# A change to a kernel

A Trainium2 kernel in raw Bass for eight cores. Each change is traced through the code before it is run; then its result is given, and at the end why.

## The inputs

From the reference program:

~~~python
kernel_name = 'mk_prb_d1_jaxref_1024_aeea22'
def setup_inputs(seed: int = 0):
    np.random.seed(seed)
    _w = jnp.asarray
    def _L0_attn_setup():
        import jax, jax.numpy as jnp
        import numpy as np
        NUM_HEADS = 16
        ENCODER_DIM = 1024
        HEAD_DIM = ENCODER_DIM // NUM_HEADS
        BATCH, SEQ_LEN = (2, 2048)
        def alibi_slopes(num_heads):
            x = (2.0 ** 8) ** (1.0 / num_heads)
            return jnp.asarray([1.0 / x ** (i + 1) for i in range(num_heads)], dtype=jnp.float32)
        key = jax.random.key(seed)
        ks = jax.random.split(key, 9)
        d = ENCODER_DIM
        s = 0.02
        return {'inputs': jax.random.normal(ks[0], (BATCH, SEQ_LEN, d), dtype=jnp.float32), 'Wq': jax.random.normal(ks[1], (d, d), dtype=jnp.float32) * s, 'bq': jax.random.normal(ks[2], (d,), dtype=jnp.float32) * s, 'Wk': jax.random.normal(ks[3], (d, d), dtype=jnp.float32) * s, 'bk': jax.random.normal(ks[4], (d,), dtype=jnp.float32) * s, 'Wv': jax.random.normal(ks[5], (d, d), dtype=jnp.float32) * s, 'bv': jax.random.normal(ks[6], (d,), dtype=jnp.float32) * s, 'Wo': jax.random.normal(ks[7], (d, d), dtype=jnp.float32) * s, 'bo': jax.random.normal(ks[8], (d,), dtype=jnp.float32) * s}
    _L0_attn_in = _L0_attn_setup()
    def _L0_ffn_setup():
        import jax, jax.numpy as jnp
        import numpy as np
        D_IN, D_HID = (1024, 4096)
        def _ternary(key, shape):
            return jax.random.randint(key, shape, -1, 2).astype(jnp.float32)
        def _tlin(x, w, s):
            return jnp.einsum('bsi,oi->bso', x, w) * s
        key = jax.random.key(seed)
        ks = jax.random.split(key, 12)
        inv = lambda fan: 1.0 / np.sqrt(fan).astype(np.float32)
        return {'x': jax.random.normal(ks[0], (4, 2048, D_IN), dtype=jnp.float32), 'w1_w': _ternary(ks[1], (D_HID, D_IN)), 'w1_s': jax.random.uniform(ks[2], (D_HID,), dtype=jnp.float32) * inv(D_IN), 'w2_w': _ternary(ks[3], (D_HID, D_IN)), 'w2_s': jax.random.uniform(ks[4], (D_HID,), dtype=jnp.float32) * inv(D_IN), 'h1_w': _ternary(ks[5], (D_HID, D_HID)), 'h1_s': jax.random.uniform(ks[6], (D_HID,), dtype=jnp.float32) * inv(D_HID), 'h2_w': _ternary(ks[7], (D_HID, D_HID)), 'h2_s': jax.random.uniform(ks[8], (D_HID,), dtype=jnp.float32) * inv(D_HID), 'w3_w': _ternary(ks[9], (D_IN, D_HID)), 'w3_s': jax.random.uniform(ks[10], (D_IN,), dtype=jnp.float32) * inv(D_HID)}
    _L0_ffn_in = _L0_ffn_setup()
    _d = {
        "L0_attn_inputs": _L0_attn_in["inputs"],
        "L0_attn_Wq": _L0_attn_in["Wq"],
        "L0_attn_bq": _L0_attn_in["bq"],
        "L0_attn_Wk": _L0_attn_in["Wk"],
        "L0_attn_bk": _L0_attn_in["bk"],
        "L0_attn_Wv": _L0_attn_in["Wv"],
        "L0_attn_bv": _L0_attn_in["bv"],
        "L0_attn_Wo": _L0_attn_in["Wo"],
        "L0_attn_bo": _L0_attn_in["bo"],
        "L0_ffn_w1_w": _L0_ffn_in["w1_w"],
        "L0_ffn_w1_s": _L0_ffn_in["w1_s"],
        "L0_ffn_w2_w": _L0_ffn_in["w2_w"],
        "L0_ffn_w2_s": _L0_ffn_in["w2_s"],
        "L0_ffn_h1_w": _L0_ffn_in["h1_w"],
        "L0_ffn_h1_s": _L0_ffn_in["h1_s"],
        "L0_ffn_h2_w": _L0_ffn_in["h2_w"],
        "L0_ffn_h2_s": _L0_ffn_in["h2_s"],
        "L0_ffn_w3_w": _L0_ffn_in["w3_w"],
        "L0_ffn_w3_s": _L0_ffn_in["w3_s"],
    }
    _x0 = _d["L0_attn_inputs"]
    _d["L0_attn_inputs"] = jax.random.normal(jax.random.fold_in(jax.random.key(seed), 1), (4, 4096, 1024), dtype=_x0.dtype)
    del _x0
    return _d
~~~

## The kernel

This version passes the check below. Parts that the changes do not touch are left out, as marked.

~~~python
import math
from contextlib import ExitStack
import numpy as np
import concourse.bass as bass
import concourse.mybir as mybir
from concourse.bass_utils import run_bass_kernel_spmd
F32 = mybir.dt.float32
BF16 = mybir.dt.bfloat16
AF = mybir.ActivationFunctionType
ALU = mybir.AluOpType
B, S, E, H, D = 4, 4096, 1024, 16, 64
DH, QC, NKT = 4096, 2048, 32
THRESH = 64.0
EPS = 1e-5
_xb = (2.0 ** 8) ** (1.0 / H)
SLOPES32 = [float(np.float32(1.0 / _xb ** (i + 1))) for i in range(H)]
def _kt0(h):
    lo = 3968.0 - THRESH / SLOPES32[h]
    return 0 if lo <= 0 else min(NKT - 1, int(math.ceil(lo / 128.0)))
KT0 = [_kt0(h) for h in range(H)]
NP = H // 2
PK0 = [min(KT0[2 * P], KT0[2 * P + 1]) for P in range(NP)]
P0 = [min(P for P in range(NP) if PK0[P] <= kt) for kt in range(NKT)]
KOFF = [sum(NKT - PK0[p] for p in range(P)) * 128 for P in range(NP)]
NPT = sum(NKT - k for k in PK0)
VOFF = [sum(NP - P0[k] for k in range(kt)) * 192 for kt in range(NKT)]
PAIR_ORDER = [7, 0, 6, 1, 5, 2, 4, 3]
BASE = 16512
XN_AT, V_AT, K_AT, Q_AT, TAB_AT = 0, 65536, 116224, 150016, 182784
DYN_AT = TAB_AT + 3840
HN = [342, 342, 340]
TOK = [0, 684, 1368]
A_SZ = 16 * 342 * 2
P0_AT = 65792
P1_AT = P0_AT + 4 * A_SZ
C_AT = P1_AT + 4 * A_SZ
SLOT_OF = [i % 7 if i < 14 else (i - 14) % 3 for i in range(NKT)]
SLOT_NEXT = [next((j for j in range(i + 1, NKT) if SLOT_OF[j] == SLOT_OF[i]), None) for i in range(NKT)]
SLOT_USE = [sum(SLOT_OF[j] == SLOT_OF[i] for j in range(i + 1)) for i in range(NKT)]
def v_units(kt, hf):
    pa = max(P0[kt], 4 * hf)
    return [("V", kt, pa, 4 * hf + 4)] if pa < 4 * hf + 4 else []
def k_units(c, hf):
    return [("K", P, c, 0) for P in range(4 * hf + 3, 4 * hf - 1, -1) if PK0[P] < 4 * c + 4]
def tile_units(kt):
    u = v_units(kt, 1) + v_units(kt, 0)
    return u + k_units(kt // 4, 1) + k_units(kt // 4, 0) if kt % 4 == 0 else u
AFTER = [[] for _ in range(NKT)]
# ... lines 49 to 55 left out
UNITS = [u for a in AFTER for u in a]
UNIT0 = [sum(len(a) for a in AFTER[:i]) for i in range(NKT)]
NU = len(UNITS)
V_DONE = {kt: max(n for n, u in enumerate(UNITS) if u[0] == "V" and u[1] == kt) + 1 for kt in range(NKT)}
BATCHES = [[(qc, P, k) for k in range(kt, min(kt + 2, NKT))]
           for qc in range(4) for P in PAIR_ORDER for kt in range(PK0[P], NKT, 2)]
NB = len(BATCHES)
def sides(P, kt):
    return [s for s in (0, 1) if kt >= KT0[2 * P + s]]
N0 = {}
_n = 0
for _b in BATCHES:
    for _ev in _b:
        N0[_ev] = _n
        _n += len(sides(_ev[1], _ev[2]))
NS = _n
GROUP = {(qc, P): qc * NP + k for qc in range(4) for k, P in enumerate(PAIR_ORDER)}
G_END = {GROUP[qc, P]: N0[qc, P, NKT - 1] + len(sides(P, NKT - 1)) for qc in range(4) for P in range(NP)}
G_OF = {GROUP[k]: k for k in GROUP}
def attention_order():
    steps, fill = {}, []
    pend, done = [], 0
    ffn = [(k, u) for u in range(128) for k in ("w1", "w2")]
    todo, count, urgent = 0, {}, []
    for b in range(NB + 1):
        items = BATCHES[b - 1] if b else []
        for i in range(3):
            if i == 1 and urgent:
                pass
            if i < len(items):
                qc, P, kt = items[i]
                at = steps.setdefault((b, i), [])
                if kt == NKT - 1:
                    while len(pend) >= 2:
                        at.append(pend[0].pop(0))
                        if not pend[0]:
                            pend.pop(0)
                            done += 1
                            if done % NP == 0:
                                count[done // NP - 1] = 6
                    at.append(("end", GROUP[qc, P]))
                    pend.append([(s, GROUP[qc, P]) for s in range(8)])
                if pend:
                    at.append(pend[0].pop(0))
                    if not pend[0]:
                        pend.pop(0)
                        done += 1
                        if done % NP == 0:
                            count[done // NP - 1] = 6
                for q in list(count):
                    count[q] -= 1
                    if count[q] == 0:
                        del count[q]
                        urgent += [("wo", 8 * q + fo) for fo in range(8)]
        if b < NB:
            if urgent:
                fill.append(urgent.pop(0))
            else:
                fill.append(ffn[todo])
                todo += 1
    rest = [s for g in pend for s in g]
    fill += ffn[todo:] + urgent + [("wo", 24 + fo) for fo in range(8)]
    return steps, rest, fill
STEPS, STEPS_LEFT, FILL = attention_order()
NF = len(FILL)
FIDX = {t: f for f, t in enumerate(FILL)}
F_BANKS = [[6, 7][f % 2] if f < NB else [6, 7, 0, 1, 2, 5][(f - NB) % 6] for f in range(NF)]
F_LAST = {bk: max(f for f in range(NF) if F_BANKS[f] == bk) for bk in (0, 1, 2, 5, 6, 7)}
F_PREV = [max([g for g in range(f) if F_BANKS[g] == F_BANKS[f]], default=None) for f in range(NF)]
def store_pieces(tc):
    got = []
    for p in range(3):
        a, b = max(tc * 512, TOK[p]), min(tc * 512 + 512, TOK[p] + 2 * HN[p])
        if a < b:
            got.append((p, a, b))
    return got
def u_of(u):
    return u // 2, 2 * (u // 64) + u % 2
HO_CNT = [sum(len(store_pieces(u_of(v)[1])) for v in range(u % 3, u + 1, 3)) for u in range(128)]
HO_END = [[HO_CNT[max(v for v in range(64 * T + 64) if v % 3 == k)] for k in range(3)] for T in range(2)]
def ac_of(w):
    return w % 2 if w < 24 else w - 24
AC_CNT = [sum(ac_of(v) == ac_of(w) for v in range(w + 1)) for w in range(32)]
USES, USE_OF = [], {}
_c = ["C0", "C1", "C2"]
for _p in range(3):
    for _s, _ring, _m in ((0, _c + ["E0", "E1"], 32), (1, [_c[2], _c[0], _c[1], "F0"], 32),
                          (2, [_c[2], _c[0], _c[1], "G0", "G1"], 8)):
        for _k in range(_m):
# ... lines 145 to 147 left out
USE_K = {USE_OF[k]: k for k in USE_OF}
USE_CNT = [sum(USES[v][3] == USES[u][3] for v in range(u + 1)) for u in range(len(USES))]
USE_PREV = [max([v for v in range(u) if USES[v][3] == USES[u][3]], default=None) for u in range(len(USES))]
PRODUCTS = ["h11", "h21", "t4", "t2", "t3", "t1", "h22"]
C11, U2, U3, C21, U4, C22, C12 = range(7)
FREES = [None, C11, C21, U2, U3, C22, C12]
SUM_OF = {3: 2, 4: 3, 5: 1, 6: 4}
def build_nc():
    nc = bass.Bass("TRN2", target_bir_lowering=False)
    es = ExitStack()
    xk = nc.dram_tensor("xk", [NKT, 128, E], F32, kind="ExternalInput").ap()
    xT = nc.dram_tensor("xT", [8, 128, QC], F32, kind="ExternalInput").ap()
    WD = {n: nc.dram_tensor(n, [E, E], F32, kind="ExternalInput").ap() for n in ("Wq", "Wk", "Wv", "Wo")}
    cvec = nc.dram_tensor("cvec", [128, 200], F32, kind="ExternalInput").ap()
    w12 = nc.dram_tensor("w12", [32, 128, 2, 8, 128], F32, kind="ExternalInput").ap()
    h1sl = nc.dram_tensor("h1sl", [32, 128, 32, 128], F32, kind="ExternalInput").ap()
    h2sl = nc.dram_tensor("h2sl", [32, 128, 32, 128], F32, kind="ExternalInput").ap()
    w3sl = nc.dram_tensor("w3sl", [8, 128, 32, 128], F32, kind="ExternalInput").ap()
    out = nc.dram_tensor("out", [8, 128, QC], F32, kind="ExternalOutput").ap()
    h_d = nc.dram_tensor("h_d", [3, 128, 32, 684], BF16, kind="Internal").ap()
    w3_d = nc.dram_tensor("w3_d", [8, 128, 32, 128], BF16, kind="Internal").ap()
    acc_d = nc.dram_tensor("acc_d", [8, 128, QC], F32, kind="Internal").ap()
    nc.alloc_sbuf_tensor("arena", [128, 106368], BF16)
    def sb(name, shape, dt, at):
        return nc.alloc_sbuf_tensor_at(name, shape, dt, offset=BASE + at).ap()
    XN = sb("XN", [128, 2, 2, 8, 1024], BF16, XN_AT)
    V = sb("V", [128, NPT * 192], BF16, V_AT)
    K = sb("K", [128, NPT * 128], BF16, K_AT)
    Q = sb("Q", [128, 4, 8, 512], BF16, Q_AT)
    Wk = sb("Wk", [128, 8, 1024], BF16, Q_AT)
    Wv = sb("Wv", [128, 8, 1024], BF16, Q_AT + 16384)
    cv = sb("cv", [128, 200], F32, TAB_AT)
    p2 = sb("p2", [128, 512], F32, TAB_AT + 800)
    ws = sb("ws", [128, 64], F32, TAB_AT + 2848)
    idb = sb("idb", [128, 128], BF16, TAB_AT + 3104)
    st = sb("st", [128, 4, 16], F32, TAB_AT + 3360)
    eps = sb("eps", [128, 1], F32, TAB_AT + 3616)
    xin = [sb(f"xin{i}", [128, 1024], F32, DYN_AT + 4096 * i if i < 3 else V_AT + 2304 + 4096 * (i - 3))
           for i in range(7)]
    xnb = [sb(f"xnb{i}", [128, 1024], BF16, DYN_AT + 12288 + 2048 * i if i < 2 else V_AT) for i in range(3)]
    idf = sb("idf", [128, 128], F32, DYN_AT + 24576)
    XV = [sb(f"XV{i}", [128, 8, 128], BF16, DYN_AT + 16384 + 2048 * i) for i in range(4)]
    Wq = sb("Wq", [128, 8, 1024], BF16, 49152)
    eT = [sb(f"eT{i}", [128, 512], BF16, DYN_AT + 1024 * i if i < 6 else 47104 + 1024 * (i - 6)) for i in range(8)]
    CA = [sb(f"CA{i}", [128, 512], F32, DYN_AT + 6144 + 4096 * i) for i in range(2)]
    CB = [sb(f"CB{i}", [128, 512], F32, DYN_AT + 8192 + 4096 * i) for i in range(2)]
    DN = sb("DN", [128, 512], F32, 45056)
    TH = [sb(f"TH{i}", [128, 512], F32, DYN_AT + 14336 + 2048 * i) for i in range(2)]
    HO = [sb(f"HO{i}", [128, 512], BF16, DYN_AT + 18432 + 1024 * i) for i in range(3)]
    AC = [sb(f"AC{i}", [128, 512], F32, DYN_AT + 21504 + 2048 * i if i < 2 else 32768 + 2048 * (i - 2))
# ... lines 198 to 200 left out
    A = {k: sb("A" + k, [128, 16, 342], BF16, A_SZ * i if i < 6 else DYN_AT + 11008)
         for i, k in enumerate(("h11", "h21", "h22", "t1", "t2", "t3", "t4"))}
    HP = sb("HP", [128, 32, 684], BF16, P0_AT)
    HQ = sb("HQ", [128, 32, 684], BF16, P1_AT)
    SLOT = {n: sb("W" + n, [128, 32, 128], BF16, at) for n, at in (
        ("C0", C_AT), ("C1", C_AT + 8192), ("C2", C_AT + 16384), ("E0", 131072), ("E1", 139264),
        ("F0", P0_AT), ("G0", 0), ("G1", 8192))}
    BS = [sb(f"BS{i}", [128, 16, 128], BF16, at) for i, at in enumerate(
        [DYN_AT + 11008 + A_SZ, C_AT + 24576] + [P0_AT + 8192 + 4096 * i for i in range(6)])]
    G = [[sb(f"G{k}{i}", [128, 2, 342], F32, DYN_AT + 2752 * (2 * k + i)) for i in range(2)] for k in range(2)]
    TF = [[sb(f"TF{k}{i}", [128, 342], F32, P1_AT + 1376 * (2 * k + i)) for i in range(2)] for k in range(2)]
    R = {k: sb("R" + k, [128, 342], F32, DYN_AT + 1376 * i)
         for i, k in enumerate(("p1", "u2", "u3", "c11", "c12", "c21", "c22"))}
    UO = [sb(f"UO{i}", [128, 2, 342], F32, 16384 + 5504 * i) for i in range(3)]
    XO = [sb(f"XO{i}", [128, 2, 342], F32, 16384 + 5504 * i + 2752) for i in range(3)]
    PS2 = [nc.alloc_psum_tensor(f"PS{i}", [128, 1024], F32).ap() for i in range(4)]
    BK = [PS2[i // 2][:, (i % 2) * 512:(i % 2 + 1) * 512] for i in range(8)]
    def sem(n):
        return es.enter_context(nc.semaphore(n))
# ... lines 220 to 235 left out
    s_tr, s_ev, s_xv, s_u, s_ue = sem("s_tr"), sem("s_ev"), sem("s_xv"), sem("s_u"), sem("s_ue")
    s_tab, s_ones = sem("s_tab"), sem("s_ones")
    s_q, s_qa, s_qd = sem("s_q"), sem("s_qa"), sem("s_qd")
    s_qk, s_exp, s_av, s_ca, s_cb = sem("s_qk"), sem("s_exp"), sem("s_av"), sem("s_ca"), sem("s_cb")
    s_dn, s_rd, s_nm, s_ctx = sem("s_dn"), sem("s_rd"), sem("s_nm"), sem("s_ctx")
# ... lines 241 to 244 left out
    one2 = float(np.frombuffer(np.uint32(0x3F803F80).tobytes(), np.float32)[0])
    ones = V.bitcast(F32).rearrange("p (t c) -> p t c", c=96)[:, :, 32:64]
    def own(d, qc):
        return XN[:, 0, qc // 2, d, (qc % 2) * 512:(qc % 2 + 1) * 512]
    def xn_at(kt):
        c0 = (kt % 16) * 64
        return XN[:, :, kt // 16, :, c0:c0 + 64]
    def halves(pp, n):
        return PS2[pp].rearrange("p (h c) -> p h c", h=2)[:, :, 0:n]
    def unit_bank(n):
        return 3 + n % 5
    def q_evict_count(m, par):
        return sum(PAIR_ORDER[v % 8] % 2 == par for v in range(m + 1))
    Q_LAST = {unit_bank(NU + m): m for m in range(27, 32)}
    def quarters(p, j):
        r1, r2 = [SLOT[USES[USE_OF[p, 1, 2 * j + i]][3]] for i in range(2)]
        return r1[:, 0:16, :], r1[:, 16:32, :], r2[:, 0:16, :], r2[:, 16:32, :]
    def arrived(e, u):
        e.wait_ge(l_use[USES[u][3]], 16 * USE_CNT[u])
    def tensor_program(e):
# ... lines 265 to 295 left out
        def q_evicted(m):
            if PAIR_ORDER[m % 8] % 2 == 0:
                e.wait_ge(s_qa, q_evict_count(m, 0))
            else:
                e.wait_ge(s_qd, q_evict_count(m, 1))
# ... lines 301 to 311 left out
        def fill(f, lo, hi):
            kind, k = FILL[f]
            bank = BK[F_BANKS[f]]
            if lo == 0:
                if F_PREV[f] is not None:
                    e.wait_ge(s_fd, F_PREV[f] + 1)
                elif F_BANKS[f] > 5:
                    q_evicted(Q_LAST[F_BANKS[f]])
                if kind == "w1" and k % 2 == 0:
                    e.wait_ge(l_w12[k // 2 % 3], 16 * (k // 6 + 1))
                if kind == "wo" and k % 8 == 0:
                    e.wait_ge(l_wo, 16)
                    e.wait_ge(s_ctx, k + 8)
            for i in range(lo, hi):
                if kind == "wo":
                    qc, fo = k // 8, k % 8
                    t = e.matmul(bank, Wo[:, i, fo * 128:(fo + 1) * 128], Q[:, qc, i, :], start=(i == 0), stop=(i == 7))
                else:
                    j, tc = u_of(k)
                    t = e.matmul(bank, W12[j % 3][:, 0 if kind == "w1" else 1, i, :], own(i, tc),
                                 start=(i == 0), stop=(i == 7))
            if hi == 8:
                t.then_inc(s_f, 1)
        def scores(qc, P, kt):
# ... lines 336 to 339 left out
            if n >= 4:
                e.wait_ge(s_exp, n + len(sides(P, kt)) - 4)
            elif n == 2:
                q_evicted(Q_LAST[5])
            for k, s in enumerate(sides(P, kt)):
                e.matmul(BK[[0, 1, 2, 5][(n + k) % 4]], K[64 * s:64 * s + 64, ko:ko + 128],
                         Q[64 * s:64 * s + 64, qc, P, :], start=True, stop=True,
                         tile_position=(64 * s, 0)).then_inc(s_qk, 1)
        def values(qc, P, kt):
            n, g = N0[qc, P, kt], GROUP[qc, P]
            for k, s in enumerate(sides(P, kt)):
                first = kt == KT0[2 * P + s]
                e.wait_ge(s_exp, n + k + 1)
                if first and g:
                    e.wait_ge((s_ca, s_cb)[s], g)
                elif first:
                    q_evicted(Q_LAST[3 + s])
                vo = VOFF[kt] + (P - P0[kt]) * 192 + 64 * s
                e.matmul(BK[3 + s], V[:, vo:vo + 128], eT[(n + k) % 8][:, :], start=first,
                         stop=(kt == NKT - 1)).then_inc(s_av, 1)
        e.wait_ge(s_ones, 4)
        e.wait_ge(s_ue, NU)
        for b in range(NB + 1):
            prev = BATCHES[b - 1] if b else []
# ... lines 364 to 373 left out
            if b < NB:
                fill(b, 6, 8)
        e.wait_ge(s_exp, NS)
        for f in range(NB, NF):
            fill(f, 0, 8)
        for p in range(3):
            n = HN[p]
            for k in range(32):
                u, pp = USE_OF[p, 0, k], k % 4
                W = SLOT[USES[u][3]]
# ... lines 384 to 401 left out
            def bank_of(j, r):
                return BK[(7 * j + r) % 8]
            def bank_empty(j, r):
                q = 7 * j + r
                if q < 8:
                    e.wait_ge(s_g1, 32 * p + 29 + q // 2)
                elif (q - 8) % 7 == 0:
                    e.wait_ge(s_p1, 16 * p + (q - 8) // 7 + 1)
                else:
                    e.wait_ge(s_cm, 112 * p + (q - 8) // 7 * 7 + FREES[(q - 8) % 7] + 1)
            def product(j, r, W, lo, hi):
                for c in range(lo, hi):
                    m = e.matmul(bank_of(j, r)[:, 0:n], W[:, c, :], A[PRODUCTS[r]][:, c, 0:n],
                                 start=(c == 0), stop=(c == 15))
                if hi == 16:
                    m.then_inc(s_pr, 1)
# ... lines 418 to 441 left out
            for i in range(8):
                u, pp = USE_OF[p, 2, i], i % 4
                W = SLOT[USES[u][3]]
# ... lines 445 to 461 left out
    def scalar_program(e):
        def deviation(i):
            s = st[:, i % 4, :]
            e.wait_ge(s_ag, i + 1)
            e.activation(s[:, 14:15], s[:, 13:14], AF.Sqrt, bias=eps[:, 0:1], scale=1.0).then_inc(s_sd, 1)
# ... lines 467 to 469 left out
        for i in range(NKT):
            if i + 3 < NKT:
                deviation(i + 3)
            e.wait_ge(s_tr, i + 1)
            e.copy(xn_at(31 - i).rearrange("p h d r -> p d h r"),
                   BK[i % 2].bitcast(BF16).rearrange("p (d h r) -> p d h r", h=2, r=64)).then_inc(s_ev, 1)
            for n, (kind, a, b, c) in enumerate(AFTER[i], UNIT0[i]):
                bank = BK[unit_bank(n)]
                e.wait_ge(s_u, n + 1)
                if kind == "V":
                    kt, pa, m = a, b, c - b
                    vo = VOFF[kt] + (pa - P0[kt]) * 192
                    e.copy(V[:, vo:vo + m * 192].rearrange("p (m s r) -> p m s r", s=3, r=64)[:, :, 0:3:2, :],
                           bank[:, 0:m * 128].rearrange("p (m s r) -> p m s r", s=2, r=64)).then_inc(s_ue, 1)
                else:
# ... lines 485 to 487 left out
                    e.activation(K[:, ko:ko + w].rearrange("p (t h r) -> p h t r", h=2, r=64),
                                 bank[:, 0:w].rearrange("p (h t r) -> p h t r", h=2, r=64), AF.Identity,
                                 bias=cv[:, P:P + 1], scale=1.0).then_inc(s_ue, 1)
        e.wait_ge(s_u, NU)
        for m in range(32):
# ... lines 493 to 497 left out
        def gate(f):
            kind, k = FILL[f]
            if kind == "w1":
                j, tc = u_of(k)
                e.wait_ge(s_f, f + 1)
                if k >= 2:
                    e.wait_ge(s_fd, FIDX["w2", k - 2] + 1)
                e.activation(TH[k % 2][:, :], BK[F_BANKS[f]], AF.Tanh, bias=0.0,
                             scale=ws[:, j % 32:j % 32 + 1]).then_inc(s_th, 1)
        e.wait_ge(s_q, 32)
        e.wait_ge(s_tab, 1)
        for b in range(NB + 1):
            if b < NB:
                for qc, P, kt in BATCHES[b]:
                    n = N0[qc, P, kt]
                    for k, s in enumerate(sides(P, kt)):
                        h = 2 * P + s
                        e.wait_ge(s_qk, n + k + 1)
                        e.activation(eT[(n + k) % 8][:, :], BK[[0, 1, 2, 5][(n + k) % 4]], AF.Exp,
                                     bias=p2[:, h * 32 + kt:h * 32 + kt + 1], scale=0.125).then_inc(s_exp, 1)
            for i in range(2):
                for step, g in STEPS.get((b, i), ()):
                    if step == "end":
                        e.wait_ge(s_av, G_END[g])
                        if g >= 2:
                            e.wait_ge(s_ctx, g - 1)
                        e.copy(CA[g % 2][:, :], BK[3]).then_inc(s_ca, 1)
            if b < NB:
                gate(b)
        for f in range(NB, NF - 8):
            gate(f)
        for fo in range(8):
            e.wait_ge(s_fd, NF - 7 + fo)
            e.dma_start(acc_d[fo][:, 1536:2048], AC[fo][:, :]).then_inc(l_ac[fo], 16)
        def load_sum(p, i):
            q, n, t0 = (8 * p + i) % 3, HN[p], TOK[p]
            e.wait_ge(l_out[q], 16 * ((8 * p + i) // 3))
            e.dma_start(UO[q][:, :, 0:n], acc_d[i][:, t0:t0 + 2 * n].rearrange("p (h c) -> p h c", h=2)).then_inc(l_acc[q], 16)
            e.dma_start(XO[q][:, :, 0:n], xT[i][:, t0:t0 + 2 * n].rearrange("p (h c) -> p h c", h=2)).then_inc(l_xo[q], 16)
        def attention_stored(qc):
            for a in range(8):
                if qc == 3 or a < 2:
                    e.wait_ge(l_ac[a], 16 * max(AC_CNT[w] for w in range(8 * qc + 8) if ac_of(w) == a))
# ... lines 541 to 571 left out
            def gelu2(j, r, name, hf, t):
                e.wait_ge(s_cm, 112 * p + 7 * j + r + 1)
                c0 = 112 + j + 16 * hf
                e.activation(HQ[:, j + 16 * hf, t * n:(t + 1) * n], R[name][:, 0:n], AF.Gelu, bias=0.0,
                             scale=cv[:, c0:c0 + 1]).then_inc(s_g2, 1)
# ... lines 577 to 600 left out
    def vector_program(e):
        def statistics(i):
            s, x = st[:, i % 4, :], xin[SLOT_OF[i]]
            e.wait_ge(l_x[SLOT_OF[i]], 16 * SLOT_USE[i])
            if i >= 4:
                e.wait_ge(s_ap, i - 3)
            e.bn_stats(s[:, 0:6], x[:, 0:512])
            e.bn_stats(s[:, 6:12], x[:, 512:1024]).then_inc(s_bn, 1)
            e.wait_ge(s_bn, i + 1)
            e.bn_aggr(s[:, 12:14], s[:, 0:12]).then_inc(s_ag, 1)
        def normalise(i):
            s = st[:, i % 4, :]
            e.wait_ge(s_sd, i + 1)
            e.reciprocal(s[:, 15:16], s[:, 14:15]).then_inc(s_rc, 1)
            e.wait_ge(s_rc, i + 1)
            if i >= 3:
                e.wait_ge(s_tr, i - 2)
            e.tensor_scalar(xnb[i % 3][:, :], xin[SLOT_OF[i]][:, :], s[:, 12:13], s[:, 15:16],
                            ALU.subtract, ALU.mult).then_inc(s_ap, 1)
        def ones_at(k0, k1):
            return ones[:, VOFF[k0] // 192:VOFF[k1] // 192, :]
# ... lines 622 to 627 left out
        for i in range(NKT):
# ... lines 629 to 632 left out
            if i == 14:
                e.memset(ones_at(2, 16), one2).then_inc(s_ones, 1)
            if i == 1:
                e.memset(ones[:, VOFF[16] // 192:, :], one2).then_inc(s_ones, 1)
                e.wait_ge(l_cv, 16)
                for h in range(H):
                    e.tensor_scalar(p2[:, h * 32:(h + 1) * 32], cv[:, 168:200], -4095.0, SLOPES32[h],
                                    ALU.add, ALU.mult)
                e.tensor_scalar(ws[:, 0:32], cv[:, 16:48], 0.5, None, ALU.mult).then_inc(s_ones, 1)
                e.wait_ge(s_ones, 2)
                e.tensor_tensor(ws[:, 32:64], ws[:, 0:32], cv[:, 48:80], ALU.mult).then_inc(s_tab, 1)
        e.wait_ge(s_tr, 30)
        e.memset(ones_at(0, 2), one2).then_inc(s_ones, 1)
        e.wait_ge(s_u, NU)
        for m in range(32):
            qc, P = m // 8, PAIR_ORDER[m % 8]
            if P % 2 == 1:
                e.wait_ge(s_q, m + 1)
                e.tensor_scalar(Q[:, qc, P, :], BK[unit_bank(NU + m)], cv[:, 8 + P:9 + P], None,
                                ALU.add).then_inc(s_qd, 1)
        def norm_step(step, g):
            qc, P = G_OF[g]
            ca, cb = CA[g % 2], CB[g % 2]
            if step == 0:
                e.wait_ge(s_ca, g + 1)
                if g:
                    e.wait_ge(s_ctx, g)
                e.tensor_copy(DN[0:64, :], ca[64:128, :])
            elif step == 1:
                e.wait_ge(s_cb, g + 1)
                e.tensor_copy(DN[64:128, :], cb[0:64, :]).then_inc(s_dn, 1)
            elif step < 6:
                c = step - 2
                e.wait_ge(s_dn, g + 1)
                e.reciprocal(DN[:, 128 * c:128 * c + 128], DN[:, 128 * c:128 * c + 128]).then_inc(s_rd, 1)
            elif step == 6:
                e.wait_ge(s_rd, 4 * g + 4)
                e.tensor_tensor(ca[0:64, :], ca[0:64, :], DN[0:64, :], ALU.mult)
                e.tensor_tensor(ca[64:128, :], cb[64:128, :], DN[64:128, :], ALU.mult).then_inc(s_nm, 1)
            else:
                e.wait_ge(s_nm, g + 1)
                e.tensor_scalar(Q[:, qc, P, :], ca[:, :], cv[:, 144 + P:145 + P], None, ALU.add).then_inc(s_ctx, 1)
        def finish_fill(f):
            kind, k = FILL[f]
            bank = BK[F_BANKS[f]]
            if kind == "w1":
                e.wait_ge(s_th, k + 1)
                e.scalar_tensor_tensor(TH[k % 2][:, :], TH[k % 2][:, :], 1.0, bank, ALU.add, ALU.mult).then_inc(s_fd, 1)
            elif kind == "w2":
                hid = u_of(k)[0] % 32
                e.wait_ge(s_f, f + 1)
                e.wait_ge(s_fd, FIDX["w1", k] + 1)
                if k >= 3:
                    e.wait_ge(l_ho[k % 3], 16 * HO_CNT[k - 3])
                e.scalar_tensor_tensor(HO[k % 3][:, :], bank, ws[:, 32 + hid:33 + hid], TH[k % 2][:, :],
                                       ALU.mult, ALU.mult).then_inc(s_fd, 1)
            else:
                fo, a = k % 8, ac_of(k)
                e.wait_ge(s_f, f + 1)
                if AC_CNT[k] > 1:
                    e.wait_ge(l_ac[a], 16 * (AC_CNT[k] - 1))
                e.tensor_scalar(AC[a][:, :], bank, cv[:, 152 + fo:153 + fo], None, ALU.add).then_inc(s_fd, 1)
        e.wait_ge(s_q, 32)
        for b in range(NB + 1):
            for i in range(2):
                for step, g in STEPS.get((b, i), ()):
                    if step == "end":
                        e.wait_ge(s_av, G_END[g])
                        if g >= 2:
                            e.wait_ge(s_ctx, g - 1)
                        e.tensor_copy(CB[g % 2][:, :], BK[4]).then_inc(s_cb, 1)
                    else:
                        norm_step(step, g)
            if b < NB:
                finish_fill(b)
        for step, g in STEPS_LEFT:
            norm_step(step, g)
# ... lines 710 to 751 left out
            def pieces(j, lo, hi):
                for q in range(lo, hi):
                    if j < 16:
                        half_sum(j, q // 2 + 1, q % 2)
            def combine(j, r, dst, a, prod, op):
                bank = BK[(7 * j + prod) % 8]
                e.wait_ge(s_pr, 112 * p + 7 * j + prod + 1)
                if j == 0 and r == 0:
                    e.wait_ge(s_ct, 80 * p + 80)
                    e.wait_ge(s_df, 64 * p + 64)
                e.tensor_tensor(R[dst][:, 0:n], R[a][:, 0:n], bank[:, 0:n], op).then_inc(s_cm, 1)
# ... lines 763 to 801 left out
    def gpsimd_program(e):
# ... lines 803 to 807 left out
        def load_kv_weights(hf):
            c = slice(512 * hf, 512 * hf + 512)
            e.dma_start(Wv[:, :, c], WD["Wv"][:, c].rearrange("(d p) j -> p d j", p=128)).then_inc(l_wv[hf], 16)
            e.dma_start(Wk[:, :, c], WD["Wk"][:, c].rearrange("(d p) j -> p d j", p=128)).then_inc(l_wk[hf], 16)
# ... lines 812 to 825 left out
        def load_gated(j):
            e.dma_start(W12[j % 3][:, :, :, :], w12[j % 32]).then_inc(l_w12[j % 3], 16)
# ... lines 828 to 832 left out
        def load_use(u):
            _, layer, i, slot = USES[u]
            if layer == 2:
                e.wait_ge(l_w3[i], 16)
            e.dma_start(SLOT[slot][:, :, :], (h1sl, h2sl, w3_d)[layer][i]).then_inc(l_use[slot], 16)
# ... lines 838 to 850 left out
        for b in range(NB + 1):
            for i in range(2):
                for step, g in STEPS.get((b, i), ()):
                    if step == "end" and G_OF[g] == (3, 5):
                        e.wait_ge(s_av, G_END[g])
                        load_use(3)
                        load_use(4)
# ... lines 858 to 880 left out
    def sync_program(e):
        def load_x(i):
            e.dma_start(xin[SLOT_OF[i]][:, :], xk[31 - i]).then_inc(l_x[SLOT_OF[i]], 16)
# ... lines 884 to 896 left out
        def after_fill(f):
            kind, k = FILL[f]
            if kind == "w2":
                j, tc = u_of(k)
                e.wait_ge(s_fd, f + 1)
                for p, a, b in store_pieces(tc):
                    e.dma_start(h_d[p][:, j % 32, a - TOK[p]:b - TOK[p]],
                                HO[k % 3][:, a - tc * 512:b - tc * 512]).then_inc(l_ho[k % 3], 16)
            elif kind == "wo" and k < 24:
                e.wait_ge(s_fd, f + 1)
                e.dma_start(acc_d[k % 8][:, k // 8 * 512:k // 8 * 512 + 512], AC[ac_of(k)][:, :]).then_inc(l_ac[ac_of(k)], 16)
        def load_h(p, c):
            e.dma_start(HP[:, 4 * c:4 * c + 4, 0:2 * HN[p]], h_d[p][:, 4 * c:4 * c + 4, 0:2 * HN[p]]).then_inc(l_hp[c], 16)
        def gated_stored(T):
            for q in range(3):
                e.wait_ge(l_ho[q], 16 * HO_END[T][q])
        for b in range(NB + 1):
            for i in range(2):
                for step, g in STEPS.get((b, i), ()):
                    if step == "end" and G_OF[g] == (3, 5):
                        e.wait_ge(s_av, G_END[g])
                        gated_stored(0)
                        for c in range(3):
                            load_h(0, c)
                    elif step == "end" and G_OF[g] == (3, 4):
                        e.wait_ge(s_av, G_END[g])
                        for c in range(3, 5):
                            load_h(0, c)
            if b < NB:
                after_fill(b)
        e.wait_ge(s_av, NS)
        for c in range(5, 8):
            load_h(0, c)
# ... lines 930 to 942 left out
        def _(e):
            sync_program(e)
        @blk.gpsimd
        def _(e):
            gpsimd_program(e)
        @blk.tensor
        def _(e):
            tensor_program(e)
        @blk.scalar
        def _(e):
            scalar_program(e)
        @blk.vector
        def _(e):
            vector_program(e)
    es.close()
    return nc
def own_rows(par):
    return (np.arange(NKT)[:, None] * 128 + par * 64 + np.arange(64)[None, :]).reshape(-1)
# ... lines 961 to 963 left out
    def col(n, k):
        return np.asarray(ins[n], f32).reshape(k, 128).T
    def slab(w):
        o, i = w.shape
        return np.ascontiguousarray(np.asarray(w, f32).reshape(o // 128, 128, i // 128, 128).transpose(0, 3, 2, 1))
# ... lines 969 to 982 left out
        for at, n, k in ((0, "L0_attn_bk", 8), (8, "L0_attn_bq", 8), (16, "L0_ffn_w1_s", 32),
                         (48, "L0_ffn_w2_s", 32), (80, "L0_ffn_h1_s", 32), (112, "L0_ffn_h2_s", 32),
                         (144, "L0_attn_bv", 8), (152, "L0_attn_bo", 8), (160, "L0_ffn_w3_s", 8)):
# ... lines 986 to 992 left out
def kernel(**inputs):
    in_maps = make_inputs(inputs)
    nc = build_nc()
    res = run_bass_kernel_spmd(nc, in_maps, core_ids=list(range(8)))
    o = np.empty((B, S, E), dtype=np.float32)
    for c in range(8):
        o[c // 2, own_rows(c % 2)] = res.results[c]["out"].reshape(E, QC).T
    return o
~~~

## The check

Each version is built for the chip and then run in the instruction-level simulator with its race detector on. The run must end, and the outputs must be finite and agree with the reference within bounds. A version can fail by a data race, a semaphore race, a deadlock, NaN or inf, wrong values, a read of memory that it has not written, or a refusal by the build. The simulator fills memory that was never written with NaN and refuses most reads of bytes that still belong to an earlier tile.

## Change 1, to the kernel above

~~~diff
--- before.py
+++ after.py
@@ -23,10 +23,10 @@
 P0 = [min(P for P in range(NP) if PK0[P] <= kt) for kt in range(NKT)]
 KOFF = [sum(NKT - PK0[p] for p in range(P)) * 128 for P in range(NP)]
 NPT = sum(NKT - k for k in PK0)
-VOFF = [sum(NP - P0[k] for k in range(kt)) * 192 for kt in range(NKT)]
+VOFF = [sum(NP - P0[k] for k in range(kt)) * 130 for kt in range(NKT)]
 PAIR_ORDER = [7, 0, 6, 1, 5, 2, 4, 3]
 BASE = 16512
-XN_AT, V_AT, K_AT, Q_AT, TAB_AT = 0, 65536, 116224, 150016, 182784
+XN_AT, XIN_AT, V_AT, K_AT, Q_AT, TAB_AT = 0, 65536, 81888, 116224, 150016, 182784
 DYN_AT = TAB_AT + 3840
 HN = [342, 342, 340]
 TOK = [0, 684, 1368]
@@ -72,51 +72,32 @@
 GROUP = {(qc, P): qc * NP + k for qc in range(4) for k, P in enumerate(PAIR_ORDER)}
 G_END = {GROUP[qc, P]: N0[qc, P, NKT - 1] + len(sides(P, NKT - 1)) for qc in range(4) for P in range(NP)}
 G_OF = {GROUP[k]: k for k in GROUP}
-def attention_order():
-    steps, fill = {}, []
-    pend, done = [], 0
-    ffn = [(k, u) for u in range(128) for k in ("w1", "w2")]
-    todo, count, urgent = 0, {}, []
-    for b in range(NB + 1):
-        items = BATCHES[b - 1] if b else []
-        for i in range(3):
-            if i == 1 and urgent:
-                pass
-            if i < len(items):
-                qc, P, kt = items[i]
-                at = steps.setdefault((b, i), [])
-                if kt == NKT - 1:
-                    while len(pend) >= 2:
-                        at.append(pend[0].pop(0))
-                        if not pend[0]:
-                            pend.pop(0)
-                            done += 1
-                            if done % NP == 0:
-                                count[done // NP - 1] = 6
-                    at.append(("end", GROUP[qc, P]))
-                    pend.append([(s, GROUP[qc, P]) for s in range(8)])
-                if pend:
-                    at.append(pend[0].pop(0))
-                    if not pend[0]:
-                        pend.pop(0)
-                        done += 1
-                        if done % NP == 0:
-                            count[done // NP - 1] = 6
-                for q in list(count):
-                    count[q] -= 1
-                    if count[q] == 0:
-                        del count[q]
-                        urgent += [("wo", 8 * q + fo) for fo in range(8)]
-        if b < NB:
-            if urgent:
-                fill.append(urgent.pop(0))
-            else:
-                fill.append(ffn[todo])
-                todo += 1
-    rest = [s for g in pend for s in g]
-    fill += ffn[todo:] + urgent + [("wo", 24 + fo) for fo in range(8)]
-    return steps, rest, fill
-STEPS, STEPS_LEFT, FILL = attention_order()
+G_BATCH = {GROUP[qc, P]: b + 1 for b, evs in enumerate(BATCHES) for qc, P, kt in evs if kt == NKT - 1}
+G_DONE = {b: g for g, b in G_BATCH.items()}
+M_OF, M_TR = {}, {}
+_m = 0
+for _b in range(NB + 2):
+    for _ev in BATCHES[_b] if _b < NB else ():
+        for _k in range(len(sides(_ev[1], _ev[2]))):
+            M_OF[N0[_ev] + _k] = _m
+            _m += 1
+    if _b - 1 in G_DONE:
+        M_TR[G_DONE[_b - 1]] = _m
+        _m += 1
+NM = _m
+def filler_order():
+    fill, ffn = [], [(k, u) for u in range(128) for k in ("w1", "w2")]
+    urgent, todo = [], 0
+    for b in range(NB):
+        if b - 4 in G_DONE and G_DONE[b - 4] % NP == NP - 1:
+            urgent += [("wo", G_DONE[b - 4] // NP * 8 + fo) for fo in range(8)]
+        if urgent:
+            fill.append(urgent.pop(0))
+        else:
+            fill.append(ffn[todo])
+            todo += 1
+    return fill + ffn[todo:] + [("wo", 24 + fo) for fo in range(8)]
+FILL = filler_order()
 NF = len(FILL)
 FIDX = {t: f for f, t in enumerate(FILL)}
 F_BANKS = [[6, 7][f % 2] if f < NB else [6, 7, 0, 1, 2, 5][(f - NB) % 6] for f in range(NF)]
@@ -171,7 +152,7 @@
     def sb(name, shape, dt, at):
         return nc.alloc_sbuf_tensor_at(name, shape, dt, offset=BASE + at).ap()
     XN = sb("XN", [128, 2, 2, 8, 1024], BF16, XN_AT)
-    V = sb("V", [128, NPT * 192], BF16, V_AT)
+    V = sb("V", [128, NPT * 130], BF16, V_AT)
     K = sb("K", [128, NPT * 128], BF16, K_AT)
     Q = sb("Q", [128, 4, 8, 512], BF16, Q_AT)
     Wk = sb("Wk", [128, 8, 1024], BF16, Q_AT)
@@ -182,16 +163,15 @@
     idb = sb("idb", [128, 128], BF16, TAB_AT + 3104)
     st = sb("st", [128, 4, 16], F32, TAB_AT + 3360)
     eps = sb("eps", [128, 1], F32, TAB_AT + 3616)
-    xin = [sb(f"xin{i}", [128, 1024], F32, DYN_AT + 4096 * i if i < 3 else V_AT + 2304 + 4096 * (i - 3))
+    xin = [sb(f"xin{i}", [128, 1024], F32, DYN_AT + 4096 * i if i < 3 else XIN_AT + 2048 + 4096 * (i - 3))
            for i in range(7)]
-    xnb = [sb(f"xnb{i}", [128, 1024], BF16, DYN_AT + 12288 + 2048 * i if i < 2 else V_AT) for i in range(3)]
+    xnb = [sb(f"xnb{i}", [128, 1024], BF16, DYN_AT + 12288 + 2048 * i if i < 2 else XIN_AT) for i in range(3)]
     idf = sb("idf", [128, 128], F32, DYN_AT + 24576)
     XV = [sb(f"XV{i}", [128, 8, 128], BF16, DYN_AT + 16384 + 2048 * i) for i in range(4)]
     Wq = sb("Wq", [128, 8, 1024], BF16, 49152)
     eT = [sb(f"eT{i}", [128, 512], BF16, DYN_AT + 1024 * i if i < 6 else 47104 + 1024 * (i - 6)) for i in range(8)]
-    CA = [sb(f"CA{i}", [128, 512], F32, DYN_AT + 6144 + 4096 * i) for i in range(2)]
-    CB = [sb(f"CB{i}", [128, 512], F32, DYN_AT + 8192 + 4096 * i) for i in range(2)]
-    DN = sb("DN", [128, 512], F32, 45056)
+    C = [sb(f"C{i}", [128, 4, 2, 64], BF16, DYN_AT + 6144 + 1024 * i) for i in range(2)]
+    RC = sb("RC", [128, 2, 2, 4], F32, DYN_AT + 8192)
     TH = [sb(f"TH{i}", [128, 512], F32, DYN_AT + 14336 + 2048 * i) for i in range(2)]
     HO = [sb(f"HO{i}", [128, 512], BF16, DYN_AT + 18432 + 1024 * i) for i in range(3)]
     AC = [sb(f"AC{i}", [128, 512], F32, DYN_AT + 21504 + 2048 * i if i < 2 else 32768 + 2048 * (i - 2))
@@ -237,13 +217,15 @@
     s_tab, s_ones = sem("s_tab"), sem("s_ones")
     s_q, s_qa, s_qd = sem("s_q"), sem("s_qa"), sem("s_qd")
     s_qk, s_exp, s_av, s_ca, s_cb = sem("s_qk"), sem("s_exp"), sem("s_av"), sem("s_ca"), sem("s_cb")
-    s_dn, s_rd, s_nm, s_ctx = sem("s_dn"), sem("s_rd"), sem("s_nm"), sem("s_ctx")
+    s_rd, s_tp = sem("s_rd"), sem("s_tp")
     s_f, s_th, s_tm, s_fd = sem("s_f"), sem("s_th"), sem("s_tm"), sem("s_fd")
     s_h1, s_g1, s_df, s_ct = sem("s_h1"), sem("s_g1"), sem("s_df"), sem("s_ct")
     s_pr, s_bs, s_p1, s_cm, s_g2 = sem("s_pr"), sem("s_bs"), sem("s_p1"), sem("s_cm"), sem("s_g2")
     s_w3, s_ux, s_uo = sem("s_w3"), sem("s_ux"), sem("s_uo")
-    one2 = float(np.frombuffer(np.uint32(0x3F803F80).tobytes(), np.float32)[0])
-    ones = V.bitcast(F32).rearrange("p (t c) -> p t c", c=96)[:, :, 32:64]
+    ones = V.rearrange("p (t s c) -> p t s c", s=2, c=65)[:, :, :, 64:65]
+    RING = [0, 1, 2, 5]
+    def side_bank(s):
+        return BK[3 + s][:, 0:260].rearrange("p (b c) -> p b c", c=65)
     def own(d, qc):
         return XN[:, 0, qc // 2, d, (qc % 2) * 512:(qc % 2 + 1) * 512]
     def xn_at(kt):
@@ -321,7 +303,7 @@
                     e.wait_ge(l_w12[k // 2 % 3], 16 * (k // 6 + 1))
                 if kind == "wo" and k % 8 == 0:
                     e.wait_ge(l_wo, 16)
-                    e.wait_ge(s_ctx, k + 8)
+                    e.wait_ge(s_exp, M_TR[k + 7] + 1)
             for i in range(lo, hi):
                 if kind == "wo":
                     qc, fo = k // 8, k % 8
@@ -338,26 +320,35 @@
             if kt == PK0[P]:
                 q_evicted(8 * qc + PAIR_ORDER.index(P))
             if n >= 4:
-                e.wait_ge(s_exp, n + len(sides(P, kt)) - 4)
+                e.wait_ge(s_exp, M_OF[n] + len(sides(P, kt)) - 4)
             elif n == 2:
                 q_evicted(Q_LAST[5])
             for k, s in enumerate(sides(P, kt)):
-                e.matmul(BK[[0, 1, 2, 5][(n + k) % 4]], K[64 * s:64 * s + 64, ko:ko + 128],
+                e.matmul(BK[RING[M_OF[n + k] % 4]], K[64 * s:64 * s + 64, ko:ko + 128],
                          Q[64 * s:64 * s + 64, qc, P, :], start=True, stop=True,
                          tile_position=(64 * s, 0)).then_inc(s_qk, 1)
         def values(qc, P, kt):
             n, g = N0[qc, P, kt], GROUP[qc, P]
             for k, s in enumerate(sides(P, kt)):
                 first = kt == KT0[2 * P + s]
-                e.wait_ge(s_exp, n + k + 1)
+                e.wait_ge(s_exp, M_OF[n + k] + 1)
                 if first and g:
                     e.wait_ge((s_ca, s_cb)[s], g)
                 elif first:
                     q_evicted(Q_LAST[3 + s])
-                vo = VOFF[kt] + (P - P0[kt]) * 192 + 64 * s
-                e.matmul(BK[3 + s], V[:, vo:vo + 128], eT[(n + k) % 8][:, :], start=first,
-                         stop=(kt == NKT - 1)).then_inc(s_av, 1)
-        e.wait_ge(s_ones, 4)
+                vo = VOFF[kt] + (P - P0[kt]) * 130 + 65 * s
+                for qb in range(4):
+                    t = e.matmul(side_bank(s)[:, qb, :], eT[(n + k) % 8][:, 128 * qb:128 * qb + 128], V[:, vo:vo + 65],
+                                 start=(first and qb == 0), stop=(kt == NKT - 1), skip_group_check=True)
+                t.then_inc(s_av, 1)
+        def transposed(g):
+            e.wait_ge(s_exp, M_TR[g] - 3)
+            e.wait_ge(s_cb, g + 1)
+            bank = BK[RING[M_TR[g] % 4]].bitcast(BF16)
+            for qb in range(4):
+                t = e.transpose(bank[:, 128 * qb:128 * qb + 128], C[g % 2][:, qb, :, :].rearrange("p s r -> p (s r)"), idb[:, :])
+            t.then_inc(s_tp, 1)
+        e.wait_ge(s_ones, 3)
         e.wait_ge(s_ue, NU)
         for b in range(NB + 1):
             prev = BATCHES[b - 1] if b else []
@@ -371,9 +362,12 @@
                 fill(b, 4, 6)
             if len(prev) == 2:
                 values(*prev[1])
+            if b - 1 in G_DONE:
+                transposed(G_DONE[b - 1])
             if b < NB:
                 fill(b, 6, 8)
-        e.wait_ge(s_exp, NS)
+        transposed(31)
+        e.wait_ge(s_exp, M_TR[31])
         for f in range(NB, NF):
             fill(f, 0, 8)
         for p in range(3):
@@ -478,9 +472,9 @@
                 e.wait_ge(s_u, n + 1)
                 if kind == "V":
                     kt, pa, m = a, b, c - b
-                    vo = VOFF[kt] + (pa - P0[kt]) * 192
-                    e.copy(V[:, vo:vo + m * 192].rearrange("p (m s r) -> p m s r", s=3, r=64)[:, :, 0:3:2, :],
-                           bank[:, 0:m * 128].rearrange("p (m s r) -> p m s r", s=2, r=64)).then_inc(s_ue, 1)
+                    vo = VOFF[kt] + (pa - P0[kt]) * 130
+                    e.copy(V[:, vo:vo + m * 130].rearrange("p (m c) -> p m c", c=65)[:, :, 0:64],
+                           bank[:, 0:m * 128].rearrange("p (m r) -> p m r", r=64)).then_inc(s_ue, 1)
                 else:
                     P, cb = a, b
                     t0, t1 = max(4 * cb, PK0[P]), 4 * cb + 4
@@ -506,6 +500,11 @@
                              scale=ws[:, j % 32:j % 32 + 1]).then_inc(s_th, 1)
         e.wait_ge(s_q, 32)
         e.wait_ge(s_tab, 1)
+        def context(g):
+            qc, P = G_OF[g]
+            e.wait_ge(s_tp, g + 1)
+            e.activation(Q[:, qc, P, :], BK[RING[M_TR[g] % 4]].bitcast(BF16)[:, 0:512], AF.Identity,
+                         bias=cv[:, 144 + P:145 + P], scale=1.0).then_inc(s_exp, 1)
         for b in range(NB + 1):
             if b < NB:
                 for qc, P, kt in BATCHES[b]:
@@ -513,17 +512,13 @@
                     for k, s in enumerate(sides(P, kt)):
                         h = 2 * P + s
                         e.wait_ge(s_qk, n + k + 1)
-                        e.activation(eT[(n + k) % 8][:, :], BK[[0, 1, 2, 5][(n + k) % 4]], AF.Exp,
+                        e.activation(eT[(n + k) % 8][:, :], BK[RING[M_OF[n + k] % 4]], AF.Exp,
                                      bias=p2[:, h * 32 + kt:h * 32 + kt + 1], scale=0.125).then_inc(s_exp, 1)
-            for i in range(2):
-                for step, g in STEPS.get((b, i), ()):
-                    if step == "end":
-                        e.wait_ge(s_av, G_END[g])
-                        if g >= 2:
-                            e.wait_ge(s_ctx, g - 1)
-                        e.copy(CA[g % 2][:, :], BK[3]).then_inc(s_ca, 1)
+            if b - 1 in G_DONE:
+                context(G_DONE[b - 1])
             if b < NB:
                 gate(b)
+        context(31)
         for f in range(NB, NF - 8):
             gate(f)
         for fo in range(8):
@@ -618,7 +613,7 @@
             e.tensor_scalar(xnb[i % 3][:, :], xin[SLOT_OF[i]][:, :], s[:, 12:13], s[:, 15:16],
                             ALU.subtract, ALU.mult).then_inc(s_ap, 1)
         def ones_at(k0, k1):
-            return ones[:, VOFF[k0] // 192:VOFF[k1] // 192, :]
+            return ones[:, VOFF[k0] // 130:VOFF[k1] // 130, :, :]
         e.memset(eps[:, :], EPS)
         e.memset(idf[:, :], 1.0).then_inc(s_idf, 1)
         for i in range(3):
@@ -631,9 +626,9 @@
             if i + 2 < NKT:
                 normalise(i + 2)
             if i == 14:
-                e.memset(ones_at(2, 16), one2).then_inc(s_ones, 1)
+                e.memset(ones_at(0, 3), 1.0).then_inc(s_ones, 1)
             if i == 1:
-                e.memset(ones[:, VOFF[16] // 192:, :], one2).then_inc(s_ones, 1)
+                e.memset(ones[:, VOFF[3] // 130:, :, :], 1.0).then_inc(s_ones, 1)
                 e.wait_ge(l_cv, 16)
                 for h in range(H):
                     e.tensor_scalar(p2[:, h * 32:(h + 1) * 32], cv[:, 168:200], -4095.0, SLOPES32[h],
@@ -641,8 +636,6 @@
                 e.tensor_scalar(ws[:, 0:32], cv[:, 16:48], 0.5, None, ALU.mult).then_inc(s_ones, 1)
                 e.wait_ge(s_ones, 2)
                 e.tensor_tensor(ws[:, 32:64], ws[:, 0:32], cv[:, 48:80], ALU.mult).then_inc(s_tab, 1)
-        e.wait_ge(s_tr, 30)
-        e.memset(ones_at(0, 2), one2).then_inc(s_ones, 1)
         e.wait_ge(s_u, NU)
         for m in range(32):
             qc, P = m // 8, PAIR_ORDER[m % 8]
@@ -650,28 +643,17 @@
                 e.wait_ge(s_q, m + 1)
                 e.tensor_scalar(Q[:, qc, P, :], BK[unit_bank(NU + m)], cv[:, 8 + P:9 + P], None,
                                 ALU.add).then_inc(s_qd, 1)
-        def norm_step(step, g):
-            qc, P = G_OF[g]
-            ca, cb = CA[g % 2], CB[g % 2]
-            if step == 0:
-                e.wait_ge(s_ca, g + 1)
-                if g:
-                    e.wait_ge(s_ctx, g)
-                e.tensor_copy(DN[0:64, :], ca[64:128, :])
-            elif step == 1:
-                e.wait_ge(s_cb, g + 1)
-                e.tensor_copy(DN[64:128, :], cb[0:64, :]).then_inc(s_dn, 1)
-            elif step < 6:
-                c = step - 2
-                e.wait_ge(s_dn, g + 1)
-                e.reciprocal(DN[:, 128 * c:128 * c + 128], DN[:, 128 * c:128 * c + 128]).then_inc(s_rd, 1)
-            elif step == 6:
-                e.wait_ge(s_rd, 4 * g + 4)
-                e.tensor_tensor(ca[0:64, :], ca[0:64, :], DN[0:64, :], ALU.mult)
-                e.tensor_tensor(ca[64:128, :], cb[64:128, :], DN[64:128, :], ALU.mult).then_inc(s_nm, 1)
-            else:
-                e.wait_ge(s_nm, g + 1)
-                e.tensor_scalar(Q[:, qc, P, :], ca[:, :], cv[:, 144 + P:145 + P], None, ALU.add).then_inc(s_ctx, 1)
+        def normalised(g):
+            e.wait_ge(s_av, G_END[g])
+            if g >= 2:
+                e.wait_ge(s_tp, g - 1)
+            for s in range(2):
+                e.reciprocal(RC[:, g % 2, s, :], side_bank(s)[:, :, 64]).then_inc(s_rd, 1)
+            for s in range(2):
+                e.wait_ge(s_rd, 2 * g + s + 1)
+                e.tensor_tensor(C[g % 2][:, :, s, :], side_bank(s)[:, :, 0:64],
+                                RC[:, g % 2, s, :].unsqueeze(2).to_broadcast([128, 4, 64]), ALU.mult
+                                ).then_inc((s_ca, s_cb)[s], 1)
         def finish_fill(f):
             kind, k = FILL[f]
             bank = BK[F_BANKS[f]]
@@ -694,19 +676,10 @@
                 e.tensor_scalar(AC[a][:, :], bank, cv[:, 152 + fo:153 + fo], None, ALU.add).then_inc(s_fd, 1)
         e.wait_ge(s_q, 32)
         for b in range(NB + 1):
-            for i in range(2):
-                for step, g in STEPS.get((b, i), ()):
-                    if step == "end":
-                        e.wait_ge(s_av, G_END[g])
-                        if g >= 2:
-                            e.wait_ge(s_ctx, g - 1)
-                        e.tensor_copy(CB[g % 2][:, :], BK[4]).then_inc(s_cb, 1)
-                    else:
-                        norm_step(step, g)
+            if b in G_DONE:
+                normalised(G_DONE[b])
             if b < NB:
                 finish_fill(b)
-        for step, g in STEPS_LEFT:
-            norm_step(step, g)
         for f in range(NB, NF):
             finish_fill(f)
         for p in range(3):
@@ -849,9 +822,9 @@
                 load_use(0)
                 load_use(1)
         for b in range(NB + 1):
-            for i in range(2):
-                for step, g in STEPS.get((b, i), ()):
-                    if step == "end" and G_OF[g] == (3, 5):
+            for g in [G_DONE[b]] if b in G_DONE else ():
+                if True:
+                    if G_OF[g] == (3, 5):
                         e.wait_ge(s_av, G_END[g])
                         load_use(3)
                         load_use(4)
@@ -911,14 +884,14 @@
             for q in range(3):
                 e.wait_ge(l_ho[q], 16 * HO_END[T][q])
         for b in range(NB + 1):
-            for i in range(2):
-                for step, g in STEPS.get((b, i), ()):
-                    if step == "end" and G_OF[g] == (3, 5):
+            for g in [G_DONE[b]] if b in G_DONE else ():
+                if True:
+                    if G_OF[g] == (3, 5):
                         e.wait_ge(s_av, G_END[g])
                         gated_stored(0)
                         for c in range(3):
                             load_h(0, c)
-                    elif step == "end" and G_OF[g] == (3, 4):
+                    elif G_OF[g] == (3, 4):
                         e.wait_ge(s_av, G_END[g])
                         for c in range(3, 5):
                             load_h(0, c)
~~~

### Trace

1. The hunks in order.
   - `VOFF` stride goes from 192 to 130; `XIN_AT` = 65536 is new and `V_AT` becomes 81888.
   - `attention_order` is replaced by `G_BATCH`, `G_DONE`, `M_OF`, `M_TR`, `filler_order`.
   - `V` shrinks; `xin3..6` and `xnb2` move to `XIN_AT`; `CA`, `CB`, `DN` give way to `C`, `RC`.
   - `s_dn`, `s_nm`, `s_ctx` go and `s_tp` comes; `ones`, `RING`, `side_bank` are defined.
   - Tensor: ring banks are indexed by `M_OF`, `values` makes four 65-column matmuls, `transposed` is new, and `s_ones` 4→3 and `s_exp` NS→`M_TR[31]` change.
   - Scalar: the V copy layout changes, `context` is new, the `CA` copy is removed.
   - Vector: memset ranges change and `normalised` replaces `norm_step`.
   - gpsimd and sync: the same triggers are taken from `G_DONE`.

2. Constants. `64*2**((h+1)/2)` gives KT0 = 31,30,30,29,29,27,26,23,20,15,9,0,0,0,0,0. PK0 = 30,29,27,23,15,0,0,0, so NPT = 2+3+5+9+17+96 = 132. V takes 132*130*2 = 34320 bytes, 81888..116208, below `K_AT` = 116224. Batches per qc are 1+2+3+5+9+16*3 = 68, so NB = 272. Exps per qc are 243, so NS = 972.

3. Does `xin6` corrupt V? It covers 79872..83968, and its last 2080 bytes are V's first eight 260-byte units. Units 0..8 are kt 0..2. Slot 6 is last used at i=13, normalised at loop trip 11 on Vector. `e.memset(ones_at(0, 3), 1.0)` comes at trip 14, after `statistics(17)` has waited for `s_ap` 14, which covers that read, and the trip-1 memset starts at unit 9, byte 2340, clear of it. `xnb2` ends at 67584, so dropping the `s_tr` 30 memset costs nothing. V data for kt 0..2 is copied only after matmuls of tiles i≥29. The `s_ones` increments are the trip-1 memset, the `ws` scaling and the trip-14 memset: three, matching `e.wait_ge(s_ones, 3)`.

4. Who writes each V column? The copy fills `[:, :, 0:64]` of 2m blocks of 65; `ones` fills column 64 of each. `V[:, vo:vo + 65]` with `+ 65 * s` reads exactly one block. The start is a multiple of 2 bytes, which the Trainium skill's SBUF page asks of bf16.

5. Can four column groups share bank 3 or 4? `start=(first and qb == 0)` clears the written bits of the whole bank over all four quadrants; groups qb 1..3 then find clear bits and overwrite, and later tiles add. This is the first of the two idioms in the Trainium skill's PSUM page, with disjoint columns 65*qb, 1040 bytes in all. No second start occurs before the next group, which waits on `(s_ca, s_cb)[s] >= g`.

6. Normalisation. `reciprocal` reads column 64, `[128,4]`, into `RC`; `s_rd >= 2*g+s+1` separates it from its use. The multiply has one PSUM input and one SBUF broadcast, legal for Vector. `C[g % 2]` reuse waits for `s_tp >= g-1`, meaning transpose g-2. `transposed` waits only on `s_cb`, but side 0's multiply is earlier on Vector's strict FIFO, and the old `s_nm` likewise covered two multiplies.

7. Placement of `C` and `RC`: DYN+6144..8192 and 8192..8256, after eT (0..6144) and before TH (14336). Earlier `xin1`/`xin2` contents are read by Vector before, and its wait for `s_u` NU covers those reads. Later `G` writes by Scalar follow tensor work behind `transposed(31)`.

8. HP loads over the moved V. `load_h` c<3 reaches 82208, the first 320 bytes of V, units 0 and 1, only pairs 5..7, all done at (3,5). c<5 reaches 93152, V byte 11264, unit 43, all kt<15; only pair 3 from kt 23 is left then. The rest waits for NS. Closed.

9. The shared ring. Scalar's order is exps of batch b, then `context(G_DONE[b-1])`; `M_OF`/`M_TR` count in that order, and `M_TR[31]` falls in trip 273, matching the trailing `context(31)`. A score at m = `M_OF[n]`+len-1 needs m-4 released, count `M_OF[n]`+len-4: the line has that. `transposed` at m waits for m-3, also right. The bf16 transpose writes 128-column runs, unit step and even. `context` writes Q only after `s_tp`, and the group's scores precede that on Tensor.

10. Deadlock? For g=0, `G_BATCH` = 16: `values` of batch 15 run in Tensor trip 16, Vector normalises at trip 16, Tensor transposes at trip 17 after issuing scores of batch 16's successors, and Scalar's context follows batch 17's exps. For g=7, end 68, context is in trip 69, and wo starts at b=72 waiting `M_TR[7]+1`. `normalised(2)` at 33 needs `transposed(0)` at 17. No cycle in the printed waits. Part of the `scores` body and the tensor loop's head are left out.

11. The end of attention. The old `e.wait_ge(s_exp, NS)` meant every reader of banks 0,1,2,5 had finished. The new lines are `transposed(31)` then `e.wait_ge(s_exp, M_TR[31])`. `M_TR[31]` = 972+31 = 1003. Does 1003 include context 31? That context is event number 1003 counted from 0, so it raises `s_exp` to 1004. The wait is met without it.

12. Which bank, and who writes it next? 1003 % 4 = 3, so `RING[3]` = bank 5. `context(31)` reads bank 5 after `s_tp` 32. The tail fills take banks 6,7,0,1,2,5, so f = 277 is the first on bank 5. `F_PREV[277]` is None, as no earlier fill used bank 5, and `elif F_BANKS[f] > 5` is false: no bank wait.

13. Could something else order it? There are 24 early wo fills, so 248 ffn items are done at f=272. f=272 (w1 124) waits `s_fd` 271, f=273 (w2 124) waits `s_fd` 272, and both name finishes of fills ≤271. Vector finishes fill 271 before `normalised(31)`, so they say nothing of context 31. f=274, 275 (unit 125) have no wait; f=276 (w1 126) waits only `l_w12[0]` for slab 63. The gpsimd lines that gate that load are left out; its buffer was last read by units 120 and 121, fill ≤267. f=277 is w2 126 and has no wait. The first wait covering the context is `M_TR[31] + 1`, at the wo fill f=280, after the write.

14. So Tensor's matmul into bank 5 and Scalar's read of bank 5 are unordered. In practice five fills of eight matmuls lie between, so values would probably survive, but no semaphore orders the pair. The Trainium skill's PSUM page states that PSUM must be guarded by bank × quadrant, since the engines are not arbitrated.

15. Forecast: layout, counts and accumulation close, and no earlier fault appears. The one fault is the tail wait short by one, an unordered write after read on bank 5 between fill 277 and `context(31)`, which a race detector should report. The remaining doubt is an order hidden in the left-out gpsimd lines.

Verdict before the run: it fails with a data race (chance of passing: 14 in 100).

### Result

The version failed with a data race.

~~~text
PsumBankConflict: PSUM bank conflict (core 0): PE WRITE(PS2) and the earlier Activation READ(PS2) both use PSUM bank 5, partitions 0-31, and nothing orders them: the earlier instruction is Activation instruction #1285 and engine PE is only synchronized with Activation instructions through #1284.
Prior Instruction I-28970 : ACT Activation out=[dt.bfloat16@Q_46_set+13824:[[16384, 128], [1, 512]]] in=[dt.bfloat16@PS2_set+1024:[[2048, 128], [1, 512]], dt.float32@cv_49_set+147:[[200, 128], [1, 1]], 1, 0] func=ActivationFunctionType.Identity  update:S[s_exp]++1
Current Instruction I-12123 :  PE Matmult out=[dt.float32@PS2_set+512:[[1024, 128], [1, 512]]] in=[dt.bfloat16@XN_43_set+8192:[[32768, 128], [1, 512]], dt.bfloat16@W120_95_set+1024:[[2048, 128], [1, 128]]] start_tensor_calc=True stop_tensor_calc=False tile_size=(128, 128) tile_position=(0, 0) 
~~~

## Trying a fix

Steps 11 to 14 found this fault. Activation #1285 is `context(31)`, reading bank 5 (PS2, byte 1024) for Q; PE is synchronized only through #1284, as `M_TR[31]` = 1003 excludes it. The PE write is fill 277. The wait must count 1004.

~~~diff
--- before.py
+++ after.py
@@ -368,5 +368,5 @@
                 fill(b, 6, 8)
         transposed(31)
-        e.wait_ge(s_exp, M_TR[31])
+        e.wait_ge(s_exp, M_TR[31] + 1)
         for f in range(NB, NF):
             fill(f, 0, 8)
~~~

Event 1003, counted from 0, raises `s_exp` to 1004, so every tail fill on banks 0, 1, 2 and 5 follows the last ring read. `context(31)` needs only `s_tp` 32, which `transposed(31)` raises before the wait, so no cycle arises. The other ring waits, `M_TR[g] - 3`, `M_OF[n] + len(sides(P, kt)) - 4` and `M_TR[k + 7] + 1`, count correctly. The remaining risk is a later fault behind this one, likely only in a left-out load gate. Chance of passing: 90 in 100.

The patched version passed the check.

The run confirms the count of 1004 in simulation; the patched version was not run on a chip. The try's "PS2, byte 1024" is wrong: the 1024 in the message counts bf16 elements, so the read starts at byte 2048 of PS2, which is where bank 5 begins. The patch cures the fault: the last ring read now precedes fill 277. Placed before fill 272, the wait also keeps fills 272 to 276 from overlapping `context(31)`, though none of them touches bank 5. A separate wait at fill 277 could keep that overlap; no run tested it. The forecast's left-out load gates were a guess, and no fault showed there.

## Why change 1 failed

The rule is that of the Trainium skill's PSUM page: guard by bank × quadrant with semaphores, because the hardware does not arbitrate. Before the change the ring banks had only exp readers during attention, and `e.wait_ge(s_exp, NS)` covered them all. The 32 added contexts make the total `NM` = 1004, and the final wait has to demand that total. A chip lacks the order too; an overlap would raise `PSUM_COLLISION` or spoil the read.

The trace in hindsight. The forecast before the change's run was right; steps 11 and 12 decided it.

Step 13 is false in "The first wait covering the context is `M_TR[31] + 1`, at the wo fill f=280". Fill 278 is on bank 6 with `F_PREV` 272, so it waits for `s_fd` 273. `finish_fill(272)` waits for `s_th` 125, from `gate(272)`, which Scalar issues after `context(31)`. Fill 278 thus has such a wait, still after 277, and the finding stands. Step 6's "waits only on `s_cb`" holds only for Vector's semaphores: `transposed` also waits for `s_exp` at `M_TR[g] - 3`, as step 9 uses.

Step 13's doubt about the left-out gpsimd lines is settled by the message: they do not order this pair. Step 3's V-copy order leans on the left-out `AFTER`, and step 7's `G` writes on left-out lines. Step 14's "values would probably survive" is a guess, not run. The patched version passed with the wait raised by one.

To carry over. When extra events join a counted semaphore, compare each final wait that must cover them all with the total, not with the last event's zero-based index. Then find the first later writer of each bank that those events read.
